# A change to a kernel

A Trainium2 kernel in raw Bass. Each change is traced through the code before it is run; then its result is given, and at the end why.

## The inputs

From the reference program:

~~~python
kernel_name = 'mk_xattn_ffn_d4_seqx_r4_8c924f'
~~~

The reference program's inputs, by name, type and shape:

~~~text
x: float32 [2, 1024, 256]
ctx_1024: float32 [2, 77, 256]
mask_BxS2_bf0: bool [2, 77]
mask_Bx1xSxS2_fk0: float32 [2, 1, 1024, 77]
L0_xattn_Wq: float32 [256, 256]
L0_xattn_bq: float32 [256]
L0_xattn_Wk: float32 [256, 256]
L0_xattn_bk: float32 [256]
L0_xattn_Wv: float32 [256, 256]
L0_xattn_bv: float32 [256]
L0_xattn_Wo: float32 [256, 256]
L0_xattn_bo: float32 [256]
L0_ffn_kernel: bfloat16 [256, 256]
L0_ffn_input_scale: float32 [1]
L0_ffn_kernel_scale: float32 [1]
L0_ffn_bias: bfloat16 [256]
L1_xattn_Wq: float32 [1024, 256]
L1_xattn_Wk: float32 [1024, 256]
L1_xattn_Wv: float32 [1024, 256]
L1_xattn_Wu: float32 [256, 1024]
L1_xattn_bu: float32 [256]
L1_xattn_qn_w: float32 [64]
L1_xattn_qn_b: float32 [64]
L1_xattn_kn_w: float32 [64]
L1_xattn_kn_b: float32 [64]
L1_ffn_router_w: float32 [8, 256]
L1_ffn_w1: float32 [8, 1024, 256]
L1_ffn_w2: float32 [8, 256, 1024]
L2_xattn_w1: float32 [256, 1024]
L2_xattn_b1: float32 [1024]
L2_xattn_w2: float32 [1024, 256]
L2_xattn_b2: float32 [256]
L2_xattn_g1: float32 [256]
L2_xattn_beta1: float32 [256]
L2_xattn_g2: float32 [256]
L2_xattn_beta2: float32 [256]
L2_xattn_g3: float32 [256]
L2_xattn_beta3: float32 [256]
L2_ffn_wg: float32 [256, 8]
L2_ffn_w1: float32 [8, 256, 512]
L2_ffn_w3: float32 [8, 256, 512]
L2_ffn_w2: float32 [8, 512, 256]
L3_xattn_Wq: float32 [256, 256]
L3_xattn_bq: float32 [256]
L3_xattn_Wk: float32 [256, 256]
L3_xattn_bk: float32 [256]
L3_xattn_Wv: float32 [256, 256]
L3_xattn_bv: float32 [256]
L3_xattn_Wo: float32 [256, 256]
L3_xattn_bo: float32 [256]
L3_ffn_clip_x: float32 [1]
L3_ffn_clip_down: float32 [1]
L3_ffn_w_gate: float32 [704, 256]
L3_ffn_w_up: float32 [704, 256]
L3_ffn_w_down: float32 [256, 704]
~~~

## The kernel

This version passes the check below. Parts that the changes do not touch are left out, as marked.

~~~python
from contextlib import ExitStack
import concourse.bass as bass
from concourse import mybir
F32 = mybir.dt.float32
F32R = mybir.dt.float32r
BF16 = mybir.dt.bfloat16
I32 = mybir.dt.int32
U8 = mybir.dt.uint8
ALU = mybir.AluOpType
ACT = mybir.ActivationFunctionType
AX = mybir.AxisListType
RMAX = bass.bass_isa.ReduceOp.max
P = 128
# ... lines 14 to 23 left out
HK = H * KEYS
FC = -(-HK // P)
LAST = HK - (FC - 1) * P
BANK = 512
# ... lines 28 to 80 left out
class Norm:
    STEPS = G + 3 + RSQRT_STEPS
    def __init__(self, nc, ctx, tag):
        def sb(name, shape):
            return ctx.enter_context(nc.sbuf_tensor(tag + name, shape, F32))
# ... lines 86 to 108 left out
def prepare_attention(nc, k, a):
# ... lines 110 to 113 left out
    with ExitStack() as ctx:
        def sb(name, shape, dt=F32):
            return ctx.enter_context(nc.sbuf_tensor(a.tag + name, shape, dt))
# ... lines 117 to 124 left out
        if a.normed:
# ... lines 126 to 147 left out
        def _(sp):
# ... lines 149 to 156 left out
            if a.normed:
# ... lines 158 to 174 left out
        def _(pe):
# ... lines 176 to 191 left out
            if a.normed:
# ... lines 193 to 210 left out
            for b in range(B):
                for f in range(FC):
# ... lines 213 to 221 left out
        def _(dve):
# ... lines 223 to 229 left out
            for dst, i in ((kt, 0), (vt, 1)):
                for c in range(nch):
                    src = take()[:, 0:BK]
                    if a.normed:
# ... lines 234 to 237 left out
            if a.normed:
# ... lines 239 to 250 left out
                inverse_sqrt(nc, chain, var[:], sq[:], tmp[:])
                chain(nc.vector.tensor_scalar(cols[:, 2:4, 0:1], cols[:, 2:4, 0:1], a.scale, None, ALU.mult))
                chain.wait()
                chain(nc.vector.tensor_copy(qnb[:], cols[:, 3, 0:1].broadcast_to([P, P])))
                for kc in range(KC):
                    w = a.wq_sb[:, kc, :].rearrange("p (h d) -> p h d", h=H)
                    chain(nc.vector.tensor_reduce(mean[:, kc, :], w, AX.X, ALU.add))
                chain.wait()
                chain(nc.vector.tensor_scalar(mean[:], mean[:], 1.0 / hd, None, ALU.mult))
                chain.wait()
                for kc in range(KC):
                    w = a.wq_sb[:, kc, :].rearrange("p (h d) -> p h d", h=H)
                    chain(nc.vector.tensor_tensor(w, w, spread(mean[:, kc, :], 2, [P, H, hd]), ALU.subtract))
                ktf = kt[:].rearrange("p c n -> p (c n)")
                chain(nc.vector.tensor_tensor(ktf, cen[:], sq[:], ALU.mult))
                chain.wait()
                chain(nc.vector.tensor_scalar(ktf, ktf, cols[:, 0, 0:1], cols[:, 1, 0:1], ALU.mult, ALU.add))
            else:
                dve.wait_ge(job_taken, 2 * nch)
            chain.wait()
            dve.wait_ge(cleared, 1)
            for c in range(nch):
                for b in range(B):
                    mask = spread(a.head_mask[:], 2, [P, hpc, KEYS])
                    kdst = a.kbd[:, b, c * width:(c + 1) * width].rearrange("p (j n) -> p j n", j=hpc)
                    ksrc = spread(kt[:, c, b * KEYS:(b + 1) * KEYS], 1, [P, hpc, KEYS])
                    chain(nc.vector.tensor_tensor(kdst, ksrc, mask, ALU.mult))
                    off = c * width - chunk_columns(hd, c)[0]
                    vdst = vbd[:, b, c, off:off + width].rearrange("p (j n) -> p j n", j=hpc)
                    vsrc = spread(vt[:, c, b * KEYS:(b + 1) * KEYS], 1, [P, hpc, KEYS])
                    chain(nc.vector.tensor_tensor(vdst, vsrc, mask, ALU.mult))
            chain.wait()
            dve.sem_inc(vbd_ready, 1)
            if a.normed:
                dve.sem_inc(kbd_ready, 1)
                for b in range(B):
                    for j in range(3):
                        cs = slice(j * HB * KEYS, min((j + 1) * HB * KEYS, HK))
                        nc.vector.tensor_copy(a.kb[:, b, cs], take()[:, 0:cs.stop - cs.start]).then_inc(job_taken, 1)
                dve.wait_ge(job_taken, job[0])
                chain(nc.vector.tensor_scalar(a.kbd[:], a.kbd[:], cols[:, 2, 0:1], None, ALU.mult))
            else:
                chain(nc.vector.tensor_scalar(a.kbd[:], a.kbd[:], a.scale, None, ALU.mult))
            if a.mask is not None:
                chain.wait()
                a.finish_mask(nc, dve, chain)
            for b in range(B):
                for f in range(FC):
                    rows = min(P, HK - f * P)
                    nc.vector.tensor_copy(a.vw[0:rows, b, f, :], take()[0:rows, 0:D]).then_inc(job_taken, 1)
def attention(nc, k, a):
    hd, nch = a.hd, a.hd * H // P
    with ExitStack() as ctx:
        def sb(name, shape, dt=F32):
            return ctx.enter_context(nc.sbuf_tensor(a.tag + "a_" + name, shape, dt))
        sem = Semaphores(nc, ctx, a.tag)
        norm = Norm(nc, ctx, a.tag + "a_")
        pool_pad = sb("pool_pad", [P, G])
        h = sb("h", [P, 2, G, D])
        hT = sb("hT", [P, KC, GT])
        qT = sb("qT", [P, nch, T])
        s = sb("s", [P, G, H, KEYS])
        mx = sb("mx", [P, G, H])
        den = sb("den", [P, G, H])
        pT = sb("pT", [P, 2, FC, P])
        if a.normed:
            sq = sb("sq", [P, nch, GT])
            qv, qr, qt = sb("qv", [P, NT * H]), sb("qr", [P, NT * H]), sb("qt", [P, NT * H])
        rowed = not a.normed
        ROWS_AT_ONCE = 4
        ps_s = ctx.enter_context(nc.psum_tensor(a.tag + "ps_s", [P, 4 if rowed else 3, BANK], F32))
        ps_t = ctx.enter_context(nc.psum_tensor(a.tag + "ps_t", [P, 2 if rowed else 3, BANK], F32))
        ps_m = ctx.enter_context(nc.psum_tensor(a.tag + "ps_m", [P, 2, BANK], F32))
        h_ready, hT_psum, hT_ready = sem("h_ready"), sem("hT_psum"), sem("hT_ready")
        q_psum, q_ready = sem("q_psum"), sem("q_ready")
        ssq_psum, qvar_ready = sem("ssq_psum"), sem("qvar_ready")
        scores_psum, scores_taken = sem("scores_psum"), sem("scores_taken")
        shift_added, max_ready, max_subtracted = sem("shift_added"), sem("max_ready"), sem("max_subtracted")
        exp_ready, recip_ready, probs_ready = sem("exp_ready"), sem("recip_ready"), sem("probs_ready")
        pT_psum, pT_ready = sem("pT_psum"), sem("pT_ready")
        out_psum, out_added = sem("out_psum"), sem("out_added")
        dve_chain = sem("dve_chain")
        q_incs = 2 if a.normed else 1
        block = ctx.enter_context(nc.Block())
        @block.tensor
        def _(pe):
            pe.sem_inc(hT_psum, 2)
            pe.sem_inc(out_psum, 2)
            if a.normed:
                pe.sem_inc(ssq_psum, 1)
            def turn_tokens(g):
                if g:
                    pe.wait_ge(hT_ready, g * KC)
                for u in range(G):
                    pe.wait_ge(h_ready, g * G + u + 1)
                    for kc in range(KC):
                        ins = nc.tensor.transpose(ps_t[:, kc, u * P:(u + 1) * P],
                                                  h[:, g % 2, u, kc * P:(kc + 1) * P], k.ident[:])
                ins.then_inc(hT_psum, 1)
            def queries(g):
                pe.wait_ge(hT_ready, g * KC + KC)
                for c in range(nch):
                    j = g * nch + c
                    if j >= 3:
                        pe.wait_ge(q_ready, (j - 2) * q_incs)
                    for kc in range(KC):
                        ins = nc.tensor.matmul(ps_s[:, j % 3, :], a.wq_sb[:, kc, c * P:(c + 1) * P],
                                               hT[:, kc, :], start=(kc == 0), stop=(kc == KC - 1))
                    ins.then_inc(q_psum, 1)
                if a.normed:
                    pe.wait_ge(q_ready, (g + 1) * nch * q_incs)
                    if g >= 2:
                        pe.wait_ge(qvar_ready, g - 1)
                    for u in range(G):
                        for c in range(nch):
                            ins = nc.tensor.matmul(ps_m[:, g % 2, u * H:(u + 1) * H], sq[:, c, u * P:(u + 1) * P],
                                                   k.head_select[:, c, :], start=(c == 0), stop=(c == nch - 1))
                    ins.then_inc(ssq_psum, 1)
            turn_tokens(0)
            for g in range(NG):
                if g + 1 < NG:
                    turn_tokens(g + 1)
                queries(g)
            pe.wait_ge(q_ready, NG * nch * q_incs)
            if a.normed:
                pe.wait_ge(qvar_ready, NG)
            def scores(n):
                b = n // (NT // B)
                pe.wait_ge(scores_taken, 1 + 2 * n)
                for c in range(nch if rowed else 0):
                    for j in range(ROWS_AT_ONCE):
                        ds = slice(j * P // ROWS_AT_ONCE, (j + 1) * P // ROWS_AT_ONCE)
                        at = (c * ROWS_AT_ONCE + j) * 2 * KEYS
                        ins = nc.tensor.matmul(ps_s[:, j, c * 2 * KEYS:(c + 1) * 2 * KEYS],
                                               qT[ds, c, n * P:(n + 1) * P], a.kbd[ds, b, at:at + 2 * KEYS],
                                               start=True, stop=True, tile_position=(ds.start, 0))
                for c in range(0 if rowed else nch):
                    h0, h1 = c * (P // hd), (c + 1) * (P // hd)
                    while h0 < h1:
                        bank = h0 // HB
                        e = min(h1, (bank + 1) * HB)
                        at = (h0 - bank * HB) * KEYS
                        ins = nc.tensor.matmul(ps_s[:, bank, at:at + (e - h0) * KEYS],
                                               qT[:, c, n * P:(n + 1) * P], a.kbd[:, b, h0 * KEYS:e * KEYS],
                                               start=True, stop=True)
                        h0 = e
                ins.then_inc(scores_psum, 1)
            def turn_probs(n):
                pe.wait_ge(probs_ready, n + 1)
                pe.wait_ge(pT_ready, 1 + 2 * n)
                if rowed and n >= 2:
                    pe.wait_ge(out_added, n - 1)
                flat = s[:, n % G].rearrange("p h n -> p (h n)")
                for f in range(FC):
                    rows = min(P, HK - f * P)
                    dst = ps_m[0:rows, n % 2, (f - 6) * P:(f - 5) * P] if rowed and f >= 8 else \
                        ps_t[0:rows, f // 4, f % 4 * P:f % 4 * P + P]
                    ins = nc.tensor.transpose(dst, flat[:, f * P:f * P + rows], k.ident[:])
                ins.then_inc(pT_psum, 1)
            def output(n):
                b = n // (NT // B)
                if n >= 2:
                    pe.wait_ge(out_added, n - 1)
                pe.wait_ge(pT_ready, 1 + 2 * (n + 1))
                for f in range(FC):
                    rows = min(P, HK - f * P)
                    ins = nc.tensor.matmul(ps_m[:, n % 2, 0:D], pT[0:rows, n % 2, f, :], a.vw[0:rows, b, f, :],
                                           start=(f == 0), stop=(f == FC - 1))
                ins.then_inc(out_psum, 1)
            for n in range(3):
                scores(n)
            for n in range(NT):
                turn_probs(n)
                if n + 3 < NT:
                    scores(n + 3)
                output(n)
        def tiles(eng, step):
            for u in range(G):
                step(0, u, u, first=True)
            with eng.Fori(1, NG) as g:
                for u in range(G):
                    step(g, u, g * G + u, first=False)
        @block.scalar
        def _(act):
            act.sem_inc(pT_ready, 1)
            with act.Fori(0, NG) as g:
                act.wait_ge(hT_psum, 2 + g + 1)
                for kc in range(KC):
                    nc.scalar.copy(hT[:, kc, :], ps_t[:, kc, :]).then_inc(hT_ready, 1)
                if a.normed:
                    act.wait_ge(ssq_psum, g + 1)
                for c in range(nch):
                    act.wait_ge(q_psum, g * nch + c + 1)
                    bank = ps_s[:, bass.ds((g * nch + c) % 3, 1), :].rearrange("p o n -> p (o n)")
                    out = qT[:, c, bass.ds(g * GT, GT)]
                    if a.normed:
                        nc.scalar.copy(out, bank).then_inc(q_ready, 1)
                        nc.scalar.activation(sq[:, c, :], bank, ACT.Square).then_inc(q_ready, 1)
                    else:
                        nc.scalar.activation(out, bank, ACT.Identity, bias=a.bq_sb[:, c:c + 1]).then_inc(q_ready, 1)
            def take_turned(n, u):
                act.wait_ge(pT_psum, n + 1)
# ... lines 453 to 461 stand in the diff
                nc.scalar.copy(pT[0:LAST, u % 2, FC - 1, :], flat[0:LAST, (FC - 1) * P:FC * P]).then_inc(pT_ready, 1)
            def step(g, u, n, first):
                act.wait_ge(max_subtracted, n + 1)
                nc.scalar.activation(s[:, u], s[:, u], ACT.Exp).then_inc(exp_ready, 1)
                if not first or u >= 2:
                    take_turned(n - 2, u)
            tiles(act, step)
            take_turned(NT - 2, 0)
            take_turned(NT - 1, 1)
        @block.gpsimd
        def _(pool):
            def divide(n, u):
                pool.wait_ge(recip_ready, n + 1)
                nc.gpsimd.tensor_tensor(s[:, u], s[:, u], spread(den[:, u, :], 2, [P, H, KEYS]),
                                        ALU.mult).then_inc(probs_ready, 1)
            def step(g, u, n, first):
                if a.normed:
                    pool.wait_ge(scores_taken, 1 + 2 * (n + 1))
                    nc.gpsimd.tensor_tensor(pool_pad[:, u:u + 1], k.ident[:, 0:1], k.ident[:, 0:1], ALU.mult)
                    flat = s[:, u:u + 1].rearrange("p u h n -> p u (h n)")
                    kb = a.kb[:, 0:1, :] if first else a.kb[:, bass.ds(g // (NG // B), 1), :]
                    nc.gpsimd.tensor_tensor(flat, flat, kb, ALU.add).then_inc(shift_added, 1)
                pool.wait_ge(max_ready, n + 1)
                nc.gpsimd.tensor_tensor(s[:, u], s[:, u], spread(mx[:, u, :], 2, [P, H, KEYS]),
                                        ALU.subtract).then_inc(max_subtracted, 1)
                if not first or u >= 1:
                    divide(n - 1, (u - 1) % G)
            tiles(pool, step)
            divide(NT - 1, G - 1)
        @block.vector
        def _(dve):
            dve.sem_inc(scores_taken, 1)
            per = Norm.STEPS + G
            with dve.Fori(0, NG) as g:
                chain = Chain(dve, dve_chain, g * per, norm.pad[:])
                dve.wait_ge(hT_psum, g + 1)
                norm(chain, lambda u: k.x[:, bass.ds(g * G + u, 1), :], lambda u: h[:, bass.ds(g % 2, 1), u, :],
                     h_ready)
                dve.wait_ge(h_ready, g * G + G)
                for u in range(G):
                    xt = k.x[:, bass.ds(g * G + u, 1), :]
                    chain(nc.vector.tensor_tensor(xt, xt, a.bo_sb[:].unsqueeze(1), ALU.add))
                assert chain.n == per
            chain = Chain(dve, dve_chain)
            chain.n = NG * per
            if a.normed:
                for g in range(NG):
                    dve.wait_ge(ssq_psum, 1 + g + 1)
                    nc.vector.tensor_scalar(qv[:, g * G * H:(g + 1) * G * H], ps_m[:, g % 2, 0:G * H], 1.0 / hd, EPS,
                                            ALU.mult, ALU.add).then_inc(qvar_ready, 1)
                dve.wait_ge(qvar_ready, NG)
                inverse_sqrt(nc, chain, qv[:], qr[:], qt[:])
                chain.wait()
            def take(g, u, n, first):
                dve.wait_ge(scores_psum, n + 1)
                if not first:
                    dve.wait_ge(pT_psum, n - G + 1)
                for c in range(nch if rowed else 0):
                    hs = slice(c * H // nch, (c + 1) * H // nch)
                    src = ps_s[:, :, c * 2 * KEYS:(c + 1) * 2 * KEYS].rearrange("p j (i n) -> p j i n", i=2)
                    dst = s[:, u, hs, :].rearrange("p (j i) n -> p j i n", i=2)
                    by = a.neg[:, n, :] if first else a.neg[:, bass.ds(n, 1), :].rearrange("p o n -> p (o n)")
                    nc.vector.tensor_tensor(dst, src, spread(by, 1, [P, 2, KEYS]).unsqueeze(1)
                                            .broadcast_to([P, ROWS_AT_ONCE, 2, KEYS]), ALU.add).then_inc(scores_taken, 1)
                for lo, hi in () if rowed else ((0, 2), (2, 3)):
                    hs = slice(lo * HB, min(hi * HB, H))
                    m = min(HB, hs.stop - hs.start)
                    src = ps_s[:, lo:hi, 0:m * KEYS].rearrange("p b (h n) -> p b h n", h=m)
                    dst = s[:, u, hs, :].rearrange("p (b h) n -> p b h n", b=hi - lo)
                    shape = [P, hi - lo, m, KEYS]
                    if a.normed:
                        by = qr[:, bass.ds(n * H + hs.start, hs.stop - hs.start)] if not first else \
                            qr[:, n * H + hs.start:n * H + hs.stop]
                        ins = nc.vector.tensor_tensor(dst, src, spread(by.rearrange("p (b h) -> p b h", b=hi - lo),
                                                                       3, shape), ALU.mult)
                    else:
                        by = a.neg[:, n, :] if first else a.neg[:, bass.ds(n, 1), :].rearrange("p o n -> p (o n)")
                        ins = nc.vector.tensor_tensor(dst, src, spread(by, 1, [P, m, KEYS]).unsqueeze(1)
                                                      .broadcast_to(shape), ALU.add)
                    ins.then_inc(scores_taken, 1)
                if a.normed:
# ... lines 543 to 551 left out
            def add_output(n, u):
                dve.wait_ge(out_psum, 2 + n + 1)
                xt = k.x[:, n:n + 1, :] if isinstance(n, int) else k.x[:, bass.ds(n, 1), :]
                nc.vector.tensor_tensor(xt, xt, ps_m[:, u % 2, 0:D].unsqueeze(1), ALU.add).then_inc(out_added, 1)
# ... lines 556 to 590 left out
def fp8_product(nc, k, i):
    with ExitStack() as ctx:
        def sb(name, shape, dt=F32):
            return ctx.enter_context(nc.sbuf_tensor("f8_" + name, shape, dt))
# ... lines 595 to 661 left out
        def _(act):
            with act.Fori(0, NG) as g:
                act.wait_ge(hqT_psum, g + 1)
                nc.scalar.copy(hqT[:], ps_t[:]).then_inc(hqT_ready, 1)
# ... lines 666 to 681 left out
def route(nc, k, tag, hT, router, probs):
    with ExitStack() as ctx:
        def sb(name, shape, dt=F32):
            return ctx.enter_context(nc.sbuf_tensor(tag + name, shape, dt))
# ... lines 686 to 727 left out
        def _(act):
            with act.Fori(0, NG) as g:
                act.wait_ge(hT_psum, g + 1)
                nc.scalar.copy(hg[:], ps_t[:]).then_inc(hg_ready, 1)
                if split:
                    nc.scalar.copy(hT[0][:, :, bass.ts(g, GT)], ps_t[:]).then_inc(hi_ready, 1)
                else:
                    nc.scalar.copy(hT[:, :, bass.ts(g, GT)], ps_t[:]).then_inc(hT_ready, 1)
# ... lines 736 to 763 left out
def top2_experts(nc, k, i):
    with ExitStack() as ctx:
        def sb(name, shape, dt=F32):
            return ctx.enter_context(nc.sbuf_tensor("t2_" + name, shape, dt))
# ... lines 768 to 900 left out
        def _(act):
            def rows_hi(j):
# ... lines 903 to 905 left out
                nc.scalar.copy(hT_hi[:, j % 2], ps_t(j)).then_inc(hT_hi_ready, 1)
            def weights_hi(j):
# ... lines 908 to 910 left out
                nc.scalar.copy(w1_hi[:, j % 2], w1_in[:, j % 2]).then_inc(w1_hi_ready, 1)
# ... lines 912 to 914 left out
                nc.scalar.copy(w2_hi[:, j % 2], w2_in[:, j % 2]).then_inc(w2_hi_ready, 1)
# ... lines 916 to 967 left out
def dispatch_to_tiles(nc, k, i, ctx, sem, ps, rows, total, experts, index, slot_gate, experts_ready, index_ready,
                      rows_stored):
    def sb(name, shape, dt=F32):
        return ctx.enter_context(nc.sbuf_tensor("t2d_" + name, shape, dt))
# ... lines 972 to 980 left out
    before8, before, ones = sb("before8", [P, E, E]), sb("before", [P, P]), sb("ones", [P, P], BF16)
# ... lines 982 to 1004 left out
    with nc.Block() as block:
# ... lines 1006 to 1034 left out
        def _(act):
            for g in range(NG):
                act.wait_ge(hT_psum, g + 1)
                nc.scalar.copy(hT[:, g % 2], ps[:, 2 * (g % 2):2 * (g % 2) + 2, :]).then_inc(hT_ready, 1)
# ... lines 1039 to 1201 left out
BT = NT // B
# ... lines 1203 to 1209 left out
def transformer_block(nc, k, i):
    scale = float(D) ** -0.5
    with ExitStack() as ctx:
        def sb(name, shape, dt=F32):
            return ctx.enter_context(nc.sbuf_tensor("tb_" + name, shape, dt))
# ... lines 1215 to 1220 left out
        after = sb("after", [P, P])
# ... lines 1222 to 1224 left out
        pT = sb("pT", [P, G, BT, P])
# ... lines 1226 to 1268 left out
        def _(pe):
# ... lines 1270 to 1274 left out
            def normalise(q):
# ... lines 1276 to 1284 left out
                normed.append(q)
            normed = []
            def attend_self(q):
                b, t0 = place(q)
                n0 = q * G
                pe.wait_ge(y0T_ready, len(normed))
# ... lines 1291 to 1304 left out
                for u in range(G):
# ... lines 1306 to 1320 left out
                    for j in range(t + 1):
                        ins = nc.tensor.matmul(ps[:, 6 + u % 2, 0:D], pT[:, u, j, :], y0[:, b, j, :],
# ... lines 1323 to 1325 left out
            def turn(q, y, ready, psum_sem):
                pe.wait_ge(y0T_ready, len(normed))
# ... lines 1328 to 1381 left out
        def _(act):
            def normalise(q):
                b, t0 = place(q)
                act.wait_ge(y0T_psum, q + 1)
                nc.scalar.copy(y0T[:, b, :, t0 * P:t0 * P + GT], ps[:, 4:6, :]).then_inc(y0T_ready, 1)
            def attend_self(q):
# ... lines 1388 to 1397 left out
                for u in range(G):
                    keys = (t0 + u + 1) * P
                    act.wait_ge(sT_psum, n0 + u + 1)
                    nc.scalar.copy(pT[:, u].rearrange("p j n -> p (j n)")[:, 0:keys],
# ... lines 1402 to 1404 left out
            def attend_context(q):
                n0 = q * G
                act.wait_ge(y1T_psum, q + 1)
                nc.scalar.copy(yT[:], ps[:, 4:6, :]).then_inc(y1T_ready, 1)
# ... lines 1409 to 1412 left out
                for u in range(G):
                    act.wait_ge(cT_psum, n0 + u + 1)
                    nc.scalar.copy(pcT[:, u, :], ps[0:KEYS, 4 + u % 2, u // 2 * P:u // 2 * P + P]
                                   ).then_inc(cT_ready, 1)
            def feed(q):
                act.wait_ge(y2T_psum, q + 1)
                nc.scalar.copy(yT[:], ps[:, 4:6, :]).then_inc(y2T_ready, 1)
# ... lines 1420 to 1426 left out
        def _(pool):
            chain = Chain(pool, pool_chain)
            def scale_shift(q, y, normed, which, ready):
                own = y[:, q % B]
                pool.wait_ge(normed, q * G + G)
# ... lines 1432 to 1452 left out
        def _(dve):
            chain = Chain(dve, dve_chain, 0, norm.pad[:])
            normed = {}
            def norm_sums(q, y, ready):
                norm(chain, lambda u: r[:, u, :], lambda u: y[:, q % B, u, :], ready)
                normed[ready] = q + 1
            def sums_free():
                for ready, groups in normed.items():
# ... lines 1461 to 1535 left out
def choose_tokens(nc, k, i, ctx, sem, ps, rows, total, lo, place, index, score, value_ready, choice_stored):
    def sb(name, shape, dt=F32):
        return ctx.enter_context(nc.sbuf_tensor("ct_" + name, shape, dt))
# ... lines 1539 to 1546 left out
    ones, before = sb("ones", [P, P]), sb("before", [P, P])
# ... lines 1548 to 1565 left out
    with nc.Block() as block:
# ... lines 1567 to 1584 left out
        def _(act):
            for g in range(NG):
                act.wait_ge(hT_psum, g + 1)
                nc.scalar.copy(hT[:, g % 2], ps[:, 2 * (g % 2):2 * (g % 2) + 2, :]).then_inc(hT_ready, 1)
# ... lines 1589 to 1629 left out
        def _(dve):
# ... lines 1631 to 1692 left out
            flat = probs[:].rearrange("p t e -> p (t e)")
# ... lines 1694 to 1701 left out
            chain(nc.vector.tensor_copy(s0[:], flat))
            chain.wait()
            chain(nc.vector.tensor_tensor(rest[:], flat, s0[:], ALU.subtract))
# ... lines 1705 to 1747 left out
def choice_experts(nc, k, i):
    with ExitStack() as ctx:
        def sb(name, shape, dt=F32):
            return ctx.enter_context(nc.sbuf_tensor("ch_" + name, shape, dt))
# ... lines 1752 to 1899 left out
        def _(act):
            def weight_hi(e, m):
# ... lines 1902 to 1907 left out
                nc.scalar.copy(w_hi[e % 2][m][:], w_in[m][:]).then_inc(w_hi_ready[m], 1)
            def rows_hi(s):
# ... lines 1910 to 1912 left out
                nc.scalar.copy(hT_hi[:, s % 2], ps[:, 0:2, :]).then_inc(hT_hi_ready, 1)
            def hid_round(q):
# ... lines 1915 to 1917 left out
                nc.scalar.copy(hid_hi[:, q // CHC % 2, q % CHC, :], hid[:, q % 2, :]).then_inc(hid_hi_ready, 1)
# ... lines 1919 to 2030 left out
def int8_feed_forward(nc, k, i):
    with ExitStack() as ctx:
        def sb(name, shape, dt=F32):
            return ctx.enter_context(nc.sbuf_tensor("q8_" + name, shape, dt))
# ... lines 2035 to 2113 left out
        def _(dve):
# ... lines 2115 to 2133 left out
            flat = peaks[:].rearrange("p m c g -> p m (c g)")
            chain(nc.vector.tensor_reduce(amax[:, 0:1], flat[:, 0], AX.X, ALU.max))
            chain(nc.vector.tensor_reduce(amax[:, 1:2], flat[:, 1], AX.X, ALU.min))
# ... lines 2137 to 2159 left out
def quantize_inputs(nc, k, i, wgT, wuT, wdT, w_scale, d_scale, d_row, clip, xqT, x_scale, x_inverse):
    with ExitStack() as ctx:
        def sb(name, shape, dt=F32):
            return ctx.enter_context(nc.sbuf_tensor("qi_" + name, shape, dt))
# ... lines 2164 to 2208 left out
        def _(act):
# ... lines 2210 to 2222 left out
            for j, (dst, parts, width) in enumerate(jobs):
                act.wait_ge(job_done, j + 1)
                rows = dst.shape[0]
                nc.scalar.copy(dst, ps_w[0:rows, j % 4, 0:width]).then_inc(job_taken, 1)
# ... lines 2227 to 2304 left out
def cross_attention(nc, k, a):
    nch = a.hd * H // P
    a.normed = a.hd == 64
    with ExitStack() as ctx:
        def sb(name, shape, dt=F32):
            return ctx.enter_context(nc.sbuf_tensor(a.tag + name, shape, dt))
# ... lines 2311 to 2313 left out
        a.vw = sb("vw", [P, B, FC, D])
        a.head_mask = k.head_mask64 if a.normed else k.head_mask16
        a.scale = float(a.hd) ** -0.5
        if a.normed:
# ... lines 2318 to 2361 left out
def program(nc, i, out):
    k = Shared()
    with ExitStack() as ctx:
        def sb(name, shape, dt=F32):
            return ctx.enter_context(nc.sbuf_tensor(name, shape, dt))
# ... lines 2367 to 2444 left out
~~~

## The check

Each version is built for the chip and then run in the instruction-level simulator with its race detector on. The run must end, and the outputs must be finite and agree with the reference within bounds. A version can fail by a data race, a semaphore race, a deadlock, NaN or inf, wrong values, a read of memory that it has not written, or a refusal by the build. The simulator fills memory that was never written with NaN and refuses most reads of bytes that still belong to an earlier tile.

## Change 1, to the kernel above

~~~diff
--- before.py
+++ after.py
@@ -453,9 +453,9 @@
                 act.wait_ge(out_psum, 2 + n - 1)
                 flat = ps_t[:].rearrange("p b n -> p (b n)")
                 if rowed:
-                    nc.scalar.copy(pT[:, u % 2, 0:8, :].rearrange("p f n -> p (f n)"), flat)
-                    nc.scalar.copy(pT[:, u % 2, 8, :], ps_m[:, u % 2, 2 * P:3 * P]).then_inc(pT_ready, 1)
-                    nc.scalar.copy(pT[0:LAST, u % 2, FC - 1, :], ps_m[0:LAST, u % 2, 3 * P:4 * P]).then_inc(pT_ready, 1)
+                    nc.scalar.copy(pT[:, u % 2, 0:8, :].rearrange("p f n -> p (f n)"), flat).then_inc(pT_ready, 1)
+                    nc.scalar.copy(pT[:, u % 2, 8:FC, :].rearrange("p f n -> p (f n)"), ps_m[:, u % 2, 2 * P:4 * P]
+                                   ).then_inc(pT_ready, 1)
                     return
                 nc.scalar.copy(pT[:, u % 2, 0:FC - 1, :].rearrange("p f n -> p (f n)"), flat[:, 0:(FC - 1) * P]
                                ).then_inc(pT_ready, 1)
~~~

### Trace

1. The diff has one hunk, in `take_turned(n, u)`, rowed branch.
 - The first copy, `flat` (`ps_t`, 2 banks) to `pT[:, u % 2, 0:8, :]`, gains `.then_inc(pT_ready, 1)`.
 - The copies of chunk 8 (all partitions) and chunk `FC - 1` (`0:LAST`) become one copy of `ps_m[:, u % 2, 2 * P:4 * P]` to `pT[:, u % 2, 8:FC, :]`, on all partitions, with one increment.

2. Shapes. The old code put chunk 8 at `2 * P:3 * P` and chunk `FC - 1` at `3 * P:4 * P`, and `turn_probs` uses `(f - 6) * P` for `f >= 8`. So `FC` is 10. Source and destination of the merged copy are both [128, 256], and 2P:4P is columns 256 to 511 of one 512-column bank. ScalarE may read fp32 PSUM and write SBUF, so the operand is legal.

3. Does the semaphore count move? Before: increments on the second and third copies, two per tile. After: increments on the first and second, again two. With the initial `act.sem_inc(pT_ready, 1)`, tile 0 ends at 3, tile 1 at 5, a middle tile n at 1 + 2(n + 1), tile NT - 1 at 1 + 2 NT. `turn_probs(n)` waits `1 + 2 * n` and `output(n)` waits `1 + 2 * (n + 1)`. Both thresholds need both increments of every tile concerned. The first copy used to rely on a later copy's increment and now carries its own. No deadlock here.

4. Can PE or VectorE touch the same bank during the merged read? For n = 0, 1, 2 the copies use banks 0, 1, 0 of `ps_m`; `u % 2` equals n % 2 because the call is shifted by two tiles. `turn_probs(n)` writes the bank only after `out_added` reaches n - 1, so VectorE's read of tile n - 2 is over. `output(n)` writes columns 0:D after the full `pT_ready`, and VectorE's next read waits on `out_psum`. The next transpose into the bank, n + 2, waits for `pT_ready` 1 + 2(n + 2). That closes the bank conflict, including the newly read partitions.

5. Who writes every byte the merged copy reads? In `turn_probs`: `rows = min(P, HK - f * P)` and `dst = ps_m[0:rows, n % 2, (f - 6) * P:(f - 5) * P]`. For f = 8, rows is 128: columns 256:384 are filled on all partitions. For f = 9, rows is `HK - 9 * P`, which is `LAST`. The separate `0:LAST` slices indicate a partial chunk. The constants for H and KEYS are left out, but HK = H * KEYS and three score banks of HB heads agree with 16 heads of 77 keys: 1232, so LAST = 80.

6. With that, columns 384:512 are written on partitions 0 to 79 only, while the new copy reads partitions 0 to 127. Does another writer fill partitions 80 to 127 there? `output` writes `ps_m[:, n % 2, 0:D]`; D is 256 in the 16-head, hd 16 case, so it stops at column 255. The `ssq` matmul into `ps_m` runs only under `a.normed`, and the rowed branch is the opposite. No other printed writer of `ps_m` exists in this phase. The Trainium skill's PSUM page says a write may set the written bit on inactive partitions of a quadrant, but leaves their data untouched, so no value is placed there.

7. Could the garbage be harmless? It lands in `pT[80:128, u % 2, 9, :]`, and `output` reads `pT[0:rows, n % 2, f, :]`, so the result never uses it. Arithmetic would survive; the read itself remains. The check fails a version for reading memory it has not written, and unwritten PSUM is filled with NaN.

8. Could an earlier phase have written those bytes? The PSUM tensors of `prepare_attention` and other phases are in lines left out. Even then they are another tensor's leftovers, not this tile's data.

9. Weighing: counts, bank order and shapes close. The one fault is the widened read of chunk 9 on partitions LAST to 127, met at the first rowed `take_turned`, on every schedule. The forecast is a refused read of unwritten or foreign bytes; the remaining doubt is whether an earlier phase left finite data there that is tolerated.

Verdict before the run: it reads memory that it has not written, or goes out of bounds (chance of passing: 17 in 100).

### Result

The version read memory that it had not written, or went out of bounds.

~~~text
RuntimeError: Attempt to read data for psum tensor L0_ps_m (id: 4) accessed memory that's partially uninitialized
~~~

## Trying a fix

Steps 5 and 6 found it: the uninitialized part of `L0_ps_m` is columns 384 to 511 on partitions `LAST` to 127. A repair must fill that pad before the wide copy; a memset keeps two copies, where narrowing the read would bring back the third.

~~~diff
--- before.py
+++ after.py
@@ -491,5 +491,8 @@
         @block.vector
         def _(dve):
-            dve.sem_inc(scores_taken, 1)
+            if rowed:
+                nc.vector.memset(ps_m[:, :, 3 * P:4 * P], 0.0).then_inc(scores_taken, 1)
+            else:
+                dve.sem_inc(scores_taken, 1)
             per = Norm.STEPS + G
             with dve.Fori(0, NG) as g:
~~~

The memset writes the pad in both banks. Its completion supplies the initial count of `scores_taken`, so `scores(0)` and every later transpose into `ps_m` follow it, and ScalarE follows through `pT_psum`. Transposes of chunk 9 and products in columns 0:D leave the pad alone; all counts stay equal. The remaining risk is the simulator's tracking of a VectorE write to PSUM beside TensorE's writes, or another fault hidden so far. A pass is likely. Chance of passing: 88 in 100.

The patched version passed the check.

The pass confirms that writing the pad in both banks removes the refused read; the patched version was not run on a chip. The patch cures the fault and keeps the two copies and two increments per tile. It adds one VectorE instruction per rowed call, which `scores(0)` now waits for. By the printed code the memset changes no output: the pad is still copied to `pT` rows that no product reads, and it only has to be written because the check refuses the read. The alternative place is the read itself, sliced by `LAST`.

## Why change 1 failed

The rule comes from the check: a read such as this ScalarE copy's must find every byte in its range written, on every partition it names, whether or not the value is used later. The transposes of the last chunk write `ps_m[0:rows, ...]`, and before the change the copy of that chunk used the matching `0:LAST` slice.

By the code, a chip's result would not suffer: the stale values land in `pT` rows from `LAST` up of chunk 9, and `output` reads `pT[0:rows, n % 2, f, :]`.

The trace in hindsight. The forecast was right. Step 6 decided it: chunk 9 is written on fewer partitions than the merged copy reads. The counts of step 3, 1 + 2(n + 1) after tile n, recompute correctly. Step 4's wait for the transpose n + 2 holds too: `pT_ready` reaches 1 + 2(n + 2) only after both increments of tile n + 1, and so after the copies of tile n. Step 5's 16 heads of 77 keys and `LAST` of 80, and step 6's D of 256, rested on left-out lines; the fault needs only `LAST` below 128. The result settles step 8's doubt: the checker counted some of the bytes read as uninitialized. The patched version then passed with the wide read kept, so the unwritten pad was the only fault that the check found.

To carry over. When copies are merged, compare the range of the merged read, partitions included, with the ranges that earlier writes of any kind to the same tensor have filled, above all for a last partial chunk that the old code sliced with `0:LAST`.
